# A change to a kernel

A Trainium2 kernel in raw Bass. Each change is traced through the code before it is run; then its result is given, and at the end why.

## The kernel

This version passes the check below. Parts that the changes do not touch are left out, as marked.

~~~python
from contextlib import ExitStack
import concourse.bass as bass
from concourse.bass import IndirectOffsetOnAxis
from concourse import mybir
F32 = mybir.dt.float32
F32R = mybir.dt.float32r
I32 = mybir.dt.int32
ALU = mybir.AluOpType
ACT = mybir.ActivationFunctionType
LN_EXP_SET = "natural_log_exp_and_others"
AX_X = mybir.AxisListType.X
P = 128
B = 8
HB = B // 2
D = 512
KT = D // P
T = B * P
HG = 4
G = 8
UNITS = G * B
E = 8
FH = 16
FD = D // FH
HALF = 512
EPS = 1e-5
WARM = 10
# ... lines 27 to 32 stand in the diff
def per_block(col, n):
# ... lines 34 to 36 left out
def newton_rsqrt(eng, sem, count, half, seed, tmp, out, three_halves):
    eng.tensor_tensor(tmp, seed, seed, ALU.mult).then_inc(sem, 1)
    eng.wait_ge(sem, count + 1)
    eng.tensor_tensor(tmp, tmp, half, ALU.mult).then_inc(sem, 1)
    eng.wait_ge(sem, count + 2)
    eng.tensor_tensor(tmp, three_halves[:, 0:tmp.shape[1]], tmp, ALU.subtract).then_inc(sem, 1)
    eng.wait_ge(sem, count + 3)
    return eng.tensor_tensor(out, seed, tmp, ALU.mult)
def layernorm_stats(dve, s, b, step, count):
# ... lines 46 to 68 stand in the diff
    def __init__(self, nc, ctx):
        self.nc, self.ctx, self.sems = nc, ctx, []
    def sb(self, name, shape, dt=F32):
        return self.ctx.enter_context(self.nc.sbuf_tensor(name, shape, dt))
    def sem(self, name):
        self.sems.append(self.nc.alloc_semaphore(name))
        return self.sems[-1]
    def clear_sems(self, sems=None):
        self.nc.clear_and_free_semaphores(self.sems if sems is None else sems)
        self.nc.all_engine_barrier()
def project_kv(nc, d, s):
    with ExitStack() as ctx:
# ... lines 81 to 99 left out
        bn, mv = s.bn, s.mv
# ... lines 101 to 103 left out
        xrstd = m.sb("xrstd1", [P, B])
        first_ld = [m.sem(f"first_ld{kt}") for kt in range(KT)]
# ... lines 106 to 112 stand in the diff
        w_hi_done, w_lo_done = m.sem("kvw_hi_done"), m.sem("kvw_lo_done")
# ... lines 114 to 123 left out
        xval_done, xln_ln, xseed_done = m.sem("xval1_done"), m.sem("xln1_ln"), m.sem("xseed1_done")
# ... lines 125 to 128 left out
        xT_ps = s.ps[5:7]
# ... lines 130 to 135 left out
        def _(sp):
            for kt in range(KT):
                sp.dma_start(ctx_raw[:, kt, 0:HALF], d.ctxT[:, kt, 0:HALF]).then_inc(first_ld[kt], 16)
                sp.dma_start(w_raw[:, 0, kt, :], d.kv_w[0][:, kt, :]).then_inc(first_ld[kt], 16)
            sp.dma_start(ctx_raw[:, :, HALF:T], d.ctxT[:, :, HALF:T]).then_inc(ctx_ld, 16)
            for dst, src in ((s.ident[:, :], d.ident), (qw[:, :], d.qw), (kw[:, :], d.kw),
                             (s.gates[:, 0:2], d.g_xattn), (s.gates[:, 2:4], d.g_ffn)):
# ... lines 143 to 148 stand in the diff
                if n:
                    sp.wait_ge(w_lo_done, KT * (n - 1))
                    src, ld = (d.kv_w[n], w_ld[n % 2]) if n < 5 else (d.wo[0, :, :, :], wo_ld)
                    sp.dma_start(w_raw[:, n % 2, :, :], src).then_inc(ld, 16)
# ... lines 153 to 160 left out
                if i == 3 * B + 2:
                    for q in range(2):
                        sp.wait_ge(kT_stored[q], 16 * (NK // 2))
                        sp.wait_ge(v_stored[q], 16 * (B // 2))
# ... lines 165 to 178 stand in the diff
                act.wait_ge(first_ld[kt], 32)
                act.activation(ctx_hi[:, kt, 0:HALF], ctx_raw[:, kt, 0:HALF], ACT.Copy).then_inc(ctx_hi_done, 1)
            act.wait_ge(ctx_ld, 16)
            for kt in range(KT):
                act.activation(ctx_hi[:, kt, HALF:T], ctx_raw[:, kt, HALF:T], ACT.Copy).then_inc(ctx_hi_done, 1)
# ... lines 184 to 341 left out
def attention(nc, d, s, block):
    with ExitStack() as ctx:
# ... lines 344 to 346 left out
        mv, xln2 = s.mv, s.hid
# ... lines 348 to 377 left out
        x_step, xval_done = m.sem("x1_step"), s.xval2_done
# ... lines 379 to 381 left out
        q_done, q_scaled = m.sem("q_done"), m.sem("q_scaled")
# ... lines 383 to 389 left out
        pv_done, oT_hi_done, oT_lo_done = m.sem("pv_done"), m.sem("oT_hi_done"), m.sem("oT_lo_done")
# ... lines 391 to 397 stand in the diff
        qT_ps, s_ps, pT_ps, oT_ps = s.ps[4], s.ps[5], s.ps[6], s.ps[7]
        def run(eng, stages):
            def step(g, odd, b):
                for stage, ahead in stages:
                    u = 8 * g + b + ahead
                    if not isinstance(u, int) or 0 <= u < UNITS:
                        stage(u, (b + ahead) % B, g + (b + ahead) // B, (odd + (b + ahead) // B) % 2)
            for b in range(2, B):
                step(-1, 1, b)
            for b in range(B):
                step(0, 0, b)
            with eng.Fori(0, (G - 2) // 2) as r:
                for b in range(B):
                    step(2 * r + 1, 1, b)
                for b in range(B):
                    step(2 * r + 2, 0, b)
            for b in range(B):
                step(G - 1, 1, b)
            for b in range(4):
                step(G, 0, b)
        @block.sync
        def _(sp):
# ... lines 420 to 438 left out
                sp.wait_ge(s.v_stored[q], 16 * B)
# ... lines 440 to 445 stand in the diff
            def oT_split(u, b, g, odd):
                act.wait_ge(pv_done, u + 1)
                reached(act, o_done, u)
                act.activation(oT_hi[:, :], oT_ps[:, :], ACT.Copy).then_inc(oT_hi_done, 1)
            def exps(u, b, g, odd):
# ... lines 451 to 456 left out
            def qT_copy(u, b, g, odd):
# ... lines 458 to 460 left out
            def pT_split(u, b, g, odd):
# ... lines 462 to 496 left out
            def seed_ln2(u, b, g, odd):
                if after(u, b, g, HB - 1):
                    act.wait_ge(xval_done, 1)
# ... lines 500 to 502 left out
            def copy_xT(u, b, g, odd):
                if after(u, b, g, HB - 1):
                    for n in (0, 1):
# ... lines 506 to 512 stand in the diff
            def v_split(u, b, g, odd):
# ... lines 514 to 559 left out
        def _(dve):
# ... lines 561 to 589 left out
            def pT_split(u, b, g, odd):
# ... lines 591 to 593 left out
            def accumulate(u, b, g, odd):
                dve.wait_ge(o_done, u + 1)
                reached(dve, acc_done, u)
                dve.scalar_tensor_tensor(out=s.x[:, b, :], in0=o_ps[b % 2][:, :], scalar=s.tgates[:, 0:1],
                                         in1=s.x[:, b, :], op0=ALU.mult, op1=ALU.add).then_inc(acc_done, 1)
            def x_stats(u, b, g, odd):
                if isinstance(g, int) and g == G - 1:
# ... lines 601 to 607 stand in the diff
                        dve.wait_ge(xT_done, n + 1)
                        dve.tensor_copy(s.xT2[:, :, n * P:(n + 1) * P], blocks(xT_ps[n][:, :])).then_inc(xT_copied[0], 1)
            def normalise_ln2(u, b, g, odd):
                if after(u, b, g, HB - 1):
                    dve.wait_ge(xrstd_done, 1)
                    dve.wait_ge(q_done, 8 * G - 8)
                    dve.wait_ge(o_done, 8 * G - 8)
# ... lines 615 to 620 left out
        def _(pe):
            def scores(u, b, g, odd):
# ... lines 623 to 640 left out
            def q_transpose(u, b, g, odd):
# ... lines 642 to 647 left out
            def p_transpose(u, b, g, odd):
# ... lines 649 to 653 left out
                last.then_inc(pT_done, 1)
# ... lines 655 to 660 stand in the diff
                    oh, ol = oT_hi[:, h * P:(h + 1) * P], oT_lo[:, h * P:(h + 1) * P]
# ... lines 662 to 664 left out
                last.then_inc(o_done, 1)
            def values(u, b, g, odd):
# ... lines 667 to 673 left out
# ... lines 674 to 680 stand in the diff
                        pe.wait_ge(xln_done[n // 2], n % 2 + 1)
                        for kt in range(KT):
# ... lines 683 to 691 stand in the diff
        mv, xval, xseed, xtmp, xrstd = s.mv, s.xval, s.xseed, s.xtmp, s.xrstd
        xshift = m.sb("xshift2", [P, B])
        hid, xln2 = s.hid, s.hid
        xT, yU, xg, yT = s.xT2, s.yU, s.xg, s.yT
        mT = s.mT
# ... lines 697 to 701 left out
        row, att, yval = m.sb("att_row", [P, B]), m.sb("att", [P, B]), m.sb("yval", [P, B])
        yln, yseed, ytmp, yrstd = (m.sb(n, [P, B]) for n in ("yln", "yseed", "ytmp", "yrstd"))
# ... lines 704 to 717 stand in the diff
        col_step = m.sem("col_step")
        y_done, x_done, xval3_done = m.sem("y_done"), m.sem("x2_done"), m.sem("xval3_done")
        bn_done, mv_done = m.sem("bn3_done"), m.sem("mv3_done")
        xln3_ln, xseed3_done, xrstd3_done = m.sem("xln3_ln"), m.sem("xseed3_done"), m.sem("xrstd3_done")
        newton3, xshift3_done, xln3_done = m.sem("newton3"), m.sem("xshift3_done"), m.sem("xln3_done")
        p_done, row_done, att_done = m.sem("pp_done"), m.sem("row_done"), m.sem("att_done")
# ... lines 724 to 739 stand in the diff
                        sp.wait_ge(xT_copied[1 - pair], 2)
# ... lines 741 to 766 stand in the diff
            act.activation(xseed[:, H1], xtmp[:, H1], ACT.Exp, scale=-0.5).then_inc(xseed_done, 1)
            def normalise2(b):
                act.activation(xln2[:, b, :], s.x[:, b, :], ACT.Identity, bias=xshift[:, b:b + 1],
                               scale=xrstd[:, b:b + 1]).then_inc(xln_done[2], 1)
            def copy_xT(b):
# ... lines 772 to 819 stand in the diff
            act.wait_ge(yval_done, 1)
            act.activation(yln[:, :], yval[:, :], ACT.Ln, scale=2.0).then_inc(yln_done, 1)
            act.wait_ge(yln_done, 1)
            act.activation(yseed[:, :], yln[:, :], ACT.Exp, scale=-0.5).then_inc(yseed_done, 1)
        @block.gpsimd
        def _(pool):
            def scale_ctx(bs):
# ... lines 827 to 840 stand in the diff
            def add_ctx(bs):
                for b in bs:
                    pool.wait_ge(ctx_scaled, b + 1)
                    pool.wait_ge(xln3_done, b + 1)
                    pool.tensor_tensor(s.x[:, b, :], s.x[:, b, :], ctx_res[:, b, :], ALU.add).then_inc(res_done, 1)
            for c in range(2):
                pool.wait_ge(xT_stored[c], 32)
                for jt in range(KT):
# ... lines 849 to 869 stand in the diff
                dve.wait_ge(z_done, b + 1)
                dve.tensor_copy(s.z[:, b, :], z_ps[b][:, :]).then_inc(z_copied[0], 1)
            def normalise2(b):
                dve.tensor_scalar(xln2[:, b, :], s.x[:, b, :], mv[:, b, 0:1], xrstd[:, b:b + 1],
                                  ALU.subtract, ALU.mult).then_inc(xln_done[1], 1)
            def copy_xT(b):
# ... lines 876 to 882 stand in the diff
            dve.tensor_tensor(s.tw[:, :], s.gn_w[:, :], s.tgates[:, 1:2], ALU.mult).then_inc(col_step, 1)
            dve.tensor_tensor(s.tb[:, :], s.gn_b[:, :], s.tgates[:, 1:2], ALU.mult).then_inc(col_step, 1)
            dve.wait_ge(xseed_done, 2)
            newton_rsqrt(dve, newton, 3, xval[:, H1], xseed[:, H1], xtmp[:, H1], xrstd[:, H1], s.c15)\
                .then_inc(xrstd_done, 1)
            dve.wait_ge(xrstd_done, 2)
# ... lines 889 to 919 stand in the diff
# ... lines 920 to 923 left out
# ... lines 924 to 932 stand in the diff
# ... lines 933 to 940 left out
            dve.tensor_tensor(yval[:, :], att[:, :], att[:, :], ALU.mult).then_inc(att_step, 1)
            dve.wait_ge(att_step, 2)
            dve.wait_ge(gvar_copied, 1)
            dve.tensor_tensor(yval[:, :], yval[:, :], s.gvar[:, :], ALU.mult).then_inc(att_step, 1)
# ... lines 945 to 951 left out
        def _(pe):
            def z_product(b):
                pe.matmul(z_ps[b][:, :], mT[:, :], s.ctx_nat[:, b, :], start=True, stop=True).then_inc(z_done, 1)
            def g_product(b):
                reached(pe, g_copied, b - 1)
                pe.matmul(g_ps[b % 2][:, :], s.wgT[:, :], s.ctx_nat[:, b, :], start=True, stop=True).then_inc(g_done, 1)
            def transpose_y(b):
                pe.wait_ge(yU_ld[0 if b < HB else b // 2 - 1], 16)
                reached(pe, x_done, b - 2)
                for kt in range(KT):
                    last = pe.transpose(y_ps[b % 3][:, kt * P:(kt + 1) * P],
                                        yU[:, kt, b * P:(b + 1) * P], s.ident[:, :])
                last.then_inc(y_done, 1)
            def p_product(b):
                pe.wait_ge(xln3_done, b + 1)
                if b in (2, 3):
                    pe.wait_ge(x_done, b + 5)
# ... lines 969 to 982 stand in the diff
                for kt in range(KT):
                    last = pe.transpose(xT_ps[b % 4][:, kt * P:(kt + 1) * P], xln2[:, b, kt * P:(kt + 1) * P],
                                        s.ident[:, :])
# ... lines 986 to 1037 stand in the diff
                p_product(b)
            pe.wait_ge(row_done, B)
            pe.matmul(att_ps[:, 0:B], s.group_mean[:, :], row[:, :], start=True, stop=True).then_inc(att_done, 1)
def experts(nc, d, s):
    with ExitStack() as ctx:
        m = Mem(nc, ctx)
        xln = s.g
        mv, xval, xseed = s.mv, s.xval, m.sb("xseed4", [P, B])
        xtmp, xrstd, xshift = m.sb("xtmp4", [P, B]), m.sb("xrstd4", [P, B]), m.sb("xshift4", [P, B])
# ... lines 1047 to 1058 left out
        fuller, tiles = m.sb("fuller", [P, E, B]), m.sb("tiles", [P, E])
# ... lines 1060 to 1074 left out
        bn_done, mv_done = m.sem("bn4_done"), m.sem("mv4_done")
        x3_done, xval_done, xshift_done = m.sem("x3_done"), m.sem("xval4_done"), m.sem("xshift4_done")
# ... lines 1077 to 1082 left out
        pos_done, tile_done, scattered = m.sem("pos_done"), m.sem("tile_done"), m.sem("scattered")
# ... lines 1084 to 1090 left out
        gathered, x_done, stored = [m.sem(f"gathered{b}") for b in range(B)], m.sem("x4_done"), m.sem("stored")
        xT_ps, logit_ps, rank_ps, hotT_ps = [s.ps[i] for i in (0, 1, 4, 5)], s.ps[2], s.ps[3], s.ps[4:6]
# ... lines 1093 to 1096 left out
        def run(eng, stages):
            def step(r, j):
                for stage, ahead in stages:
                    t = 2 * r + j + ahead
                    if not isinstance(t, int) or 0 <= t < SORTED:
                        stage(t, (j + ahead) % 2, r + (j + ahead) // 2)
            rounds = SORTED // 2
            for j in range(2):
                step(-1, j)
            for j in range(2):
                step(0, j)
            with eng.Fori(1, rounds - 1) as r:
                for j in range(2):
                    step(r, j)
            for k in range(5):
                step(rounds - 1 + k // 2, k % 2)
# ... lines 1113 to 1191 left out
        def _(pool):
# ... lines 1193 to 1213 left out
            for b in range(B):
                pool.indirect_dma_start(out=y_tok[:, b, :], out_offset=None, in_=d.sorted_y_rows,
                                        in_offset=IndirectOffsetOnAxis(ap=pos_i[:, b:b + 1], axis=0))\
                    .then_inc(gathered[b], 16)
        @block.vector
        def _(dve):
            dve.memset(gate_w[:, :, :], 0.0).then_inc(gate_w_set, 1)
            dve.memset(ones[:, :], 1.0).then_inc(ones_set, 1)
# ... lines 1222 to 1233 stand in the diff
                                  ALU.subtract, ALU.mult).then_inc(xln_done[1], 1)
# ... lines 1235 to 1399 left out
def flamingo(nc, a, out):
    d = Names()
    d.x = a["x"].rearrange("b t n -> t b n")
    d.ctx = a["ctx"].rearrange("b t n -> t b n")
# ... lines 1404 to 1409 left out
    d.perm_col = a["perm_col"]
    d.up, d.down = a["up_l"], a["down_l"]
    d.wt, d.wzT, d.wgT, d.wpT = a["wt"], a["wzT"], a["wgT"], a["wpT"]
    d.group_mean, d.gn_w, d.gn_b = a["group_mean"], a["gn_w"], a["gn_b"]
# ... lines 1414 to 1416 left out
    d.rows_before, d.upto = a["rows_before"], a["upto"].to_broadcast([P, E, E])
# ... lines 1418 to 1424 stand in the diff
    d.sorted_y_rows = d.sorted_y.rearrange("t p n -> (t p) n")
    d.v_scr = nc.dram_tensor("v_scr", (G, P, B, P), F32, kind="Internal").ap()
# ... lines 1427 to 1433 stand in the diff
        s.x = s.at("x_sb", [P, B, D], 0)
# ... lines 1435 to 1442 stand in the diff
        s.ident = m.sb("ident_sb", [P, P])
        s.gates, s.tgates = m.sb("gates", [P, 4]), m.sb("tgates", [P, 4])
        s.eps, s.eps_set = m.sb("eps", [P, 1]), m.sem("eps_set")
        s.c15, s.c15_set = m.sb("three_halves", [P, B]), m.sem("three_halves_set")
        s.bn, s.mv, s.xval = m.sb("bn", [P, B, 6]), m.sb("mv", [P, B, 2]), m.sb("xval", [P, B])
        s.xtmp, s.xseed, s.xrstd = m.sb("xtmp", [P, B]), m.sb("xseed", [P, B]), m.sb("xrstd", [P, B])
        s.wt, s.wzT, s.wgT, s.mT = (m.sb(n, [P, P]) for n in ("wt", "wzT", "wgT", "mT"))
        s.wpT, s.group_mean, s.perm_col = m.sb("wpT", [P, P]), m.sb("group_mean", [P, P]), m.sb("perm_col", [P, KT], I32)
        s.up, s.down = m.sb("up", [P, KT, P]), m.sb("down", [P, D])
# ... lines 1452 to 1457 stand in the diff
        s.xT2_copied = [m.sem(f"xT2_copied{i}") for i in range(2)]
# ... lines 1459 to 1468 left out
        Mem(nc, ctx).clear_sems(s.stage_sems)
# ... lines 1470 to 1476 left out
    wzT = np.zeros((P, P), np.float32)
# ... lines 1478 to 1520 left out
~~~

## The check

Each version is built for the chip and then run in the instruction-level simulator with its race detector on. The run must end, and the outputs must be finite and agree with the reference within bounds. A version can fail by a data race, a semaphore race, a deadlock, NaN or inf, wrong values, a read of memory that it has not written, or a refusal by the build. The simulator fills memory that was never written with NaN and refuses most reads of bytes that still belong to an earlier tile. The race detector takes semaphore waits and drains, with what follows from them, as order. Queue order serves between TensorE's matmuls and transposes, except in the row-tile case below; on another engine it does not order a compute instruction's write after an earlier compute instruction's read, whatever the distance. It also counts as data races, when nothing orders them, two engines on one PSUM bank and 32-partition quadrant, reads included; two matmuls from different row tiles of one tiling mode into one bank and quadrant; and two Pool instructions in which different Q7 cores both read or both write the same 16 partitions, the cores being counted from each operand's start partition. A wait on an engine's compute instruction covers its earlier compute instructions. Most reads of SBUF or PSUM bytes last written under another tensor's name are refused, padding included.

## Change 1, to the kernel above

~~~diff
--- before.py
+++ after.py
@@ -27,6 +27,9 @@
 WARM2 = 2
 SORTED = B + E - 1
 ARENA = 144 * 1024
+QTOK = 2 * P
+HALVES = ((0, HB), (HB, B))
+THIRDS = ((0, HB), (HB, HB + 2), (HB + 2, B))
 def reached(eng, sem, value):
     if not (isinstance(value, int) and value <= 0):
         eng.wait_ge(sem, value)
@@ -46,23 +49,22 @@
     dve.bn_stats(s.bn[:, b, :], s.x[:, b, :]).then_inc(step, 1)
     dve.wait_ge(step, count + 1)
     return dve.bn_aggr(s.mv[:, b, :], s.bn[:, b, :])
-def updates_with_stats(dve, s, update, updated, bn_done, mv_done, xval_done, lo=0, hi=B):
-    for i in range(lo, hi + 2):
-        if i < hi:
-            update(i).then_inc(updated, 1)
-        if lo + 1 <= i <= hi:
-            dve.wait_ge(updated, i)
-            dve.bn_stats(s.bn[:, i - 1, :], s.x[:, i - 1, :]).then_inc(bn_done, 1)
-        if i >= lo + 2:
-            dve.wait_ge(bn_done, i - 1)
-            dve.bn_aggr(s.mv[:, i - 2, :], s.bn[:, i - 2, :]).then_inc(mv_done, 1)
-        if i in (HB + 1, B + 1) and i > lo + 1:
-            layernorm_half_var(dve, s, mv_done, i - 1, i // B).then_inc(xval_done, 1)
+def updates_with_stats(dve, s, update, updated, bn_done, mv_done, xval_done, groups):
+    for lo, hi in groups:
+        for i in range(lo, hi + 2):
+            if i < hi:
+                update(i).then_inc(updated, 1)
+            if lo + 1 <= i <= hi:
+                dve.wait_ge(updated, i)
+                dve.bn_stats(s.bn[:, i - 1, :], s.x[:, i - 1, :]).then_inc(bn_done, 1)
+            if i >= lo + 2:
+                dve.wait_ge(bn_done, i - 1)
+                dve.bn_aggr(s.mv[:, i - 2, :], s.bn[:, i - 2, :]).then_inc(mv_done, 1)
+        layernorm_var(dve, s, mv_done, hi, slice(lo, hi)).then_inc(xval_done, 1)
 def negated_shift(dve, s, cols, rstd, shift):
     return dve.scalar_tensor_tensor(out=shift[:, cols], in0=s.mv[:, cols, 0], scalar=-1.0, in1=rstd[:, cols],
                                     op0=ALU.mult, op1=ALU.mult)
-def layernorm_half_var(dve, s, step, count, c=None):
-    cols = slice(0, B) if c is None else slice(c * HB, (c + 1) * HB)
+def layernorm_var(dve, s, step, count, cols):
     dve.wait_ge(step, count)
     return dve.tensor_scalar(s.xval[:, cols], s.mv[:, cols, 1], EPS, 0.5, ALU.add, ALU.mult)
 class Mem:
@@ -106,7 +108,7 @@
         ctx_ld = m.sem("ctx_ld")
         wo_ld = m.sem("wo0_ld")
         w_ld = [m.sem(f"kvw_ld{i}") for i in range(2)]
-        x_ld, mid_ld = m.sem("x_ld"), m.sem("mid_ld")
+        x_ld = m.sem("x_ld")
         small_ld = m.sem("small_ld")
         gates_ready = m.sem("gates_ready")
         ctx_hi_done, ctx_lo_done = m.sem("ctx_hi_done"), m.sem("ctx_lo_done")
@@ -143,6 +145,10 @@
                 sp.dma_start(dst, src).then_inc(small_ld, 16)
             sp.dma_start(w_raw[:, 1, :, :], d.kv_w[1]).then_inc(w_ld[1], 16)
             sp.dma_start(s.x[:, :, :], d.x).then_inc(x_ld, 16)
+            for dst, src in ((s.up[:, :, :], d.up), (s.down[:, :], d.down), (s.perm_col[:, :], d.perm_col),
+                             (s.wt[:, :], d.wt), (s.wzT[:, :], d.wzT), (s.wgT[:, :], d.wgT), (s.wpT[:, :], d.wpT),
+                             (s.group_mean[:, :], d.group_mean), (s.gn_w[:, :], d.gn_w), (s.gn_b[:, :], d.gn_b)):
+                sp.dma_start(dst, src).then_inc(s.mid_ld, 16)
             for i in range(NU):
                 w, b = divmod(i, B)
                 n = {0: 2, B - 2: 3, 2 * B - 2: 4, 3 * B - 2: 5}.get(i)
@@ -165,14 +171,9 @@
                     sp.dma_start(s.v_raw[:, :, :], d.v_scr[0]).then_inc(first_ld[0], 16)
                     sp.dma_start(s.kT[:, :], d.kT_scr[0]).then_inc(first_ld[1], 16)
                     sp.dma_start(s.mask[:, :], d.mask).then_inc(first_ld[2], 16)
-            for dst, src in ((s.up[:, :, :], d.up), (s.down[:, :], d.down), (s.perm_col[:, :], d.perm_col),
-                             (s.wt[:, :], d.wt), (s.wzT[:, :], d.wzT), (s.wgT[:, :], d.wgT), (s.wpT[:, :], d.wpT),
-                             (s.group_mean[:, :], d.group_mean), (s.gn_w[:, :], d.gn_w), (s.gn_b[:, :], d.gn_b)):
-                sp.dma_start(dst, src).then_inc(mid_ld, 16)
             for i in range(3):
                 sp.wait_ge(first_ld[i], 48)
             sp.wait_ge(wo_ld, 16)
-            sp.wait_ge(mid_ld, 160)
         @block.scalar
         def _(act):
             for kt in range(KT):
@@ -391,7 +392,7 @@
         o_done, acc_done = m.sem("o_done"), m.sem("acc_done")
         s.stage_sems = m.sems
         s.q_done, s.o_done, s.acc_done, s.pT_lo_done, s.oT_lo_done = q_done, o_done, acc_done, pT_lo_done, oT_lo_done
-        xT_ps = [s.ps[i] for i in (0, 1, 4, 5)]
+        xT_ps, z_ps = [s.ps[i] for i in (0, 1, 4, 5)], [s.ps[i] for i in (0, 3, 0, 1)]
         def after(u, b, g, last):
             return isinstance(g, int) and g == G - 1 and b == last
         q_ps, o_ps = s.ps[0:2], s.ps[2:4]
@@ -440,6 +441,10 @@
             loads(1)
             with sp.Fori(2, G) as g:
                 loads(g)
+            sp.wait_ge(q_done, 8 * G - 8)
+            sp.wait_ge(o_done, 8 * G - 8)
+            sp.dma_start(s.ctx_nat[:, :, :], d.ctx).then_inc(s.ctx_nat_ld, 16)
+            sp.wait_ge(o_done, UNITS)
         @block.scalar
         def _(act):
             act.wait_ge(qeps_set, 1)
@@ -506,7 +511,21 @@
                         act.wait_ge(xT_done, n + 1)
                         act.activation(s.xT2[:, :, n * P:(n + 1) * P], blocks(xT_ps[n][:, :]), ACT.Copy)\
                             .then_inc(xT_copied[1], 1)
-            run(act, [(oT_split, -2), (exps, 0), (qT_copy, 1), (pT_split, -1), (v_split, 2), (q_stats, 2), (seed_ln2, -3), (copy_xT, -6)]
+            def copy_z(*bs):
+                for n in bs:
+                    act.wait_ge(s.z_done, n + 1)
+                    act.activation(s.z[:, n, :], z_ps[n][:, :], ACT.Copy).then_inc(s.z_copied[1], 1)
+            def copy_z01(u, b, g, odd):
+                if after(u, b, g, B - 2):
+                    copy_z(0, 1)
+            def copy_z2(u, b, g, odd):
+                if after(u, b, g, B - 2):
+                    copy_z(2)
+            def copy_z3(u, b, g, odd):
+                if after(u, b, g, B - 1):
+                    copy_z(3)
+            run(act, [(oT_split, -2), (exps, 0), (copy_z01, 0), (qT_copy, 1), (pT_split, -1), (copy_z2, -1), (copy_z3, -1),
+                      (v_split, 2), (q_stats, 2), (seed_ln2, -3), (copy_xT, -6)]
                 + [(wq_split(kt), 7 - kt) for kt in range(KT)] + [(wo_split(h), 4 - h) for h in range(HG)])
         @block.gpsimd
         def _(pool):
@@ -601,7 +620,7 @@
                     dve.wait_ge(acc_done, u + 1)
                     layernorm_stats(dve, s, b, x_step, 2 * b).then_inc(x_step, 1)
                     if b % HB == HB - 1:
-                        layernorm_half_var(dve, s, x_step, 2 * (b + 1), b // HB).then_inc(xval_done, 1)
+                        layernorm_var(dve, s, x_step, 2 * (b + 1), slice(b + 1 - HB, b + 1)).then_inc(xval_done, 1)
             def copy_xT(u, b, g, odd):
                 if after(u, b, g, HB - 1):
                     for n in (2, 3):
@@ -655,6 +674,8 @@
             def o_proj(u, b, g, odd):
                 pe.wait_ge(oT_lo_done, u + 1)
                 reached(pe, acc_done, u - 1)
+                if after(u, b, g, B - 3):
+                    pe.wait_ge(s.z_copied[1], 2)
                 for h in range(HG):
                     if b == 0:
                         pe.wait_ge(wo_lo_done, 4 * g + h + 1)
@@ -674,7 +695,7 @@
                 pe.matmul(oT_ps[:, :], v_hi[:, b % 4, :], pT_lo[:, :], start=False, stop=True).then_inc(pv_done, 1)
             def transpose_x(u, b, g, odd):
                 if after(u, b, g, HB - 1):
-                    pe.wait_ge(q_scaled, UNITS)
+                    pe.wait_ge(s.z_copied[1], HB)
                     pe.wait_ge(qT_copied, UNITS)
                     pe.wait_ge(masked, UNITS)
                     for n in range(HB):
@@ -683,9 +704,27 @@
                             last = pe.transpose(xT_ps[n][:, kt * P:(kt + 1) * P], xln2[:, n, kt * P:(kt + 1) * P],
                                                 s.ident[:, :])
                         last.then_inc(xT_done, 1)
+            def z_product(n):
+                pe.matmul(z_ps[n][:, :], s.mT[:, :], s.ctx_nat[:, n, :], start=True, stop=True).then_inc(s.z_done, 1)
+            def z01(u, b, g, odd):
+                if after(u, b, g, B - 2):
+                    pe.wait_ge(s.ctx_nat_ld, 16)
+                    pe.wait_ge(q_scaled, u + 1)
+                    pe.wait_ge(acc_done, u - 2)
+                    z_product(0)
+                    z_product(1)
+            def z2(u, b, g, odd):
+                if after(u, b, g, B - 2):
+                    pe.wait_ge(s.z_copied[1], 1)
+                    z_product(2)
+            def z3(u, b, g, odd):
+                if after(u, b, g, B - 1):
+                    pe.wait_ge(q_scaled, UNITS)
+                    z_product(3)
+            pe.wait_ge(s.mid_ld, 16 * 10)
             pe.matmul(oT_ps[:, 0:P], s.wt[:, :], s.wzT[:, :], start=True, stop=True).then_inc(mT_done, 1)
-            run(pe, [(scores, 0), (q_proj, 2), (q_transpose, 1), (p_transpose, -1), (o_proj, -2), (values, -1),
-                     (transpose_x, -5)])
+            run(pe, [(scores, 0), (q_proj, 2), (z01, 0), (q_transpose, 1), (p_transpose, -1), (z3, -1), (o_proj, -2),
+                     (z2, -1), (values, -1), (transpose_x, -5)])
 def middle(nc, d, s, block):
     with ExitStack() as ctx:
         m = Mem(nc, ctx)
@@ -704,14 +743,14 @@
         xval_done, xln_ln, xseed_done = s.xval2_done, s.xln2_ln, s.xseed2_done
         newton, xrstd_done, xshift_done = s.xnewton2, s.xrstd2_done, m.sem("xshift2_done")
         xln_done, xT_done, xT_copied = s.xln2_done, s.xT2_done, s.xT2_copied
-        ctx_nat_ld = m.sem("ctx_nat_ld")
+        ctx_nat_ld = s.ctx_nat_ld
         xT_stored = [m.sem(f"xT2_stored{c}") for c in range(2)]
         gathered = [m.sem(f"xg_gathered{n}") for n in range(2 * KT)]
         up_done, gelu_done, down_done = m.sem("up_done"), m.sem("gelu_done"), m.sem("down_done")
         yT_copied = m.sem("yT_copied")
-        scattered = [m.sem(f"yT_scattered{c}") for c in range(2)]
+        scattered = [m.sem(f"yT_scattered{c}") for c in range(3)]
         yU_ld = [m.sem(f"yU_ld{i}") for i in range(3)]
-        z_done, z_copied = m.sem("z_done"), [m.sem(f"z_copied{i}") for i in range(2)]
+        z_done, z_copied = s.z_done, s.z_copied
         g_done, g_copied = m.sem("g_done"), m.sem("g_copied")
         zbn_done, zmv_done, gmean_done = m.sem("zbn_done"), m.sem("zmv_done"), m.sem("gmean_done")
         dev_step, gvar_done, gvar_copied = m.sem("dev_step"), m.sem("gvar_done"), m.sem("gvar_copied")
@@ -724,16 +763,27 @@
         att_step, yval_done = m.sem("att_step"), m.sem("yval_done")
         yln_done, yseed_done, yrstd_done = m.sem("yln_done"), m.sem("yseed_done"), m.sem("yrstd_done")
         res_done, ctx_scaled, centred = m.sem("res_done"), m.sem("ctx_scaled"), m.sem("centred")
-        xT_ps, z_ps = [s.ps[i] for i in (0, 1, 4, 5)], [s.ps[i] for i in (6, 7, 2, 3, 6, 7, 6, 7)]
-        up_ps, yT_ps, g_ps = s.ps[2:6], s.ps[0:2], s.ps[6:8]
+        xT_ps, z_ps = [s.ps[i] for i in (0, 1, 4, 5)], {4: s.ps[6], 5: s.ps[7], 6: s.ps[2], 7: s.ps[3]}
+        up_ps = [s.pairs[i] for i in (3, 1, 2)]
+        yT_ps, g_ps = s.ps[0:2], s.ps[6:8]
         y_ps, p_ps, sm_ps = [s.ps[i] for i in (0, 2, 3)], [s.ps[i] for i in (4, 5, 0, 2)], s.ps[1]
         att_ps = s.ps[6]
-        PACKS = 2 * KT
+        PACKS = 3 * KT
         H1 = slice(HB, B)
+        ZA, ZD = (4, 5), (6, 7)
+        def pack(k):
+            if k < KT:
+                return k, slice(0, HALF)
+            q, jt = divmod(k - KT, KT)
+            return jt, slice(HALF + q * QTOK, HALF + (q + 1) * QTOK)
+        def hidden(k, j):
+            if k < KT:
+                return hid[:, 4 * (k % 2) + 2 * j:4 * (k % 2) + 2 * j + 2, :]
+            return hid[:, 2 * (k % 4):2 * (k % 4) + 2, :].rearrange("p a (c n) -> p (a c) n", n=QTOK)[:, 2 * j:2 * j + 2, :]
+        def hidden_free(k):
+            return 0 if k < 2 else k - 1 if k < KT else (k - KT) // 2 + 3 if k < 2 * KT else k - 3
         @block.sync
         def _(sp):
-            sp.wait_ge(s.q_done, UNITS)
-            sp.dma_start(s.ctx_nat[:, :, :], d.ctx).then_inc(ctx_nat_ld, 16)
             for c in range(2):
                 for pair in range(2):
                     if c == 0:
@@ -741,26 +791,24 @@
                     else:
                         for i in range(2):
                             sp.wait_ge(xT_copied[i], 3 + pair)
-                    tok = slice(c * HALF + pair * 2 * P, c * HALF + (pair + 1) * 2 * P)
-                    sp.dma_start(d.xT_scr[c][:, pair * 2 * P:(pair + 1) * 2 * P].rearrange("(k p) n -> p k n", p=P),
+                    tok = slice(c * HALF + pair * QTOK, c * HALF + (pair + 1) * QTOK)
+                    sp.dma_start(d.xT_scr[c][:, pair * QTOK:(pair + 1) * QTOK].rearrange("(k p) n -> p k n", p=P),
                                  xT[:, :, tok]).then_inc(xT_stored[c], 16)
-            sp.wait_ge(scattered[0], 16 * KT)
-            sp.dma_start(yU[:, :, 0:HALF], d.yT_scr[0].rearrange("(k p) n -> p k n", p=P)).then_inc(yU_ld[0], 16)
-            sp.wait_ge(s.o_done, UNITS)
-            for e in (0, 1):
-                sp.dma_start(s.exp_w[:, e, :, :], d.exp_w[e]).then_inc(s.exp_ld, 16)
-            sp.wait_ge(scattered[1], 16 * KT)
-            for i in range(2):
-                sp.dma_start(yU[:, :, HALF + i * 2 * P:HALF + (i + 1) * 2 * P],
-                             d.yT_scr[1][:, i * 2 * P:(i + 1) * 2 * P].rearrange("(k p) n -> p k n", p=P))\
-                    .then_inc(yU_ld[1 + i], 16)
-            for e in (2, 3, 6, 7):
+            for c, (lo, hi) in enumerate(THIRDS):
+                sp.wait_ge(scattered[c], 16 * KT)
+                sp.dma_start(yU[:, :, lo * P:hi * P], d.yT_scr[c].rearrange("(k p) n -> p k n", p=P))\
+                    .then_inc(yU_ld[c], 16)
+            for e in (0, 1, 2, 3, 6, 7):
                 sp.dma_start(s.exp_w[:, e, :, :], d.exp_w[e]).then_inc(s.exp_ld, 16)
             sp.wait_ge(y_done, B)
             for e in (4, 5):
                 sp.dma_start(s.exp_w[:, e, :, :], d.exp_w[e]).then_inc(s.exp_ld, 16)
         @block.scalar
         def _(act):
+            def copy_z(b):
+                act.wait_ge(z_done, b + 1)
+                act.activation(s.z[:, b, :], z_ps[b][:, :], ACT.Copy).then_inc(z_copied[1], 1)
+            copy_z(4)
             act.wait_ge(xval_done, 2)
             act.activation(xtmp[:, H1], xval[:, H1], ACT.Ln, scale=2.0).then_inc(xln_ln, 1)
             act.wait_ge(xln_ln, 2)
@@ -772,48 +820,47 @@
                 act.wait_ge(xT_done, b + 1)
                 act.activation(xT[:, :, b * P:(b + 1) * P], blocks(xT_ps[b % 4][:, :]), ACT.Copy)\
                     .then_inc(xT_copied[1], 1)
-            def copy_z(b):
-                act.wait_ge(z_done, b + 1)
-                act.activation(s.z[:, b, :], z_ps[b][:, :], ACT.Copy).then_inc(z_copied[1], 1)
             def copy_g(b):
                 act.wait_ge(g_done, b + 1)
                 act.activation(s.g[:, b, :], g_ps[b % 2][:, :], ACT.Copy).then_inc(g_copied, 1)
             def seed3(c):
-                cols = slice(c * HB, (c + 1) * HB)
+                cols = slice(*THIRDS[c])
                 act.wait_ge(xval3_done, c + 1)
                 act.activation(xtmp[:, cols], xval[:, cols], ACT.Ln, scale=2.0).then_inc(xln3_ln, 1)
                 act.wait_ge(xln3_ln, c + 1)
                 act.activation(xseed[:, cols], xtmp[:, cols], ACT.Exp, scale=-0.5).then_inc(xseed3_done, 1)
             def normalise3(c):
                 act.wait_ge(xshift3_done, c + 1)
-                for b in range(c * HB, (c + 1) * HB):
+                for b in range(*THIRDS[c]):
                     reached(act, p_done, b - HB + 1)
                     act.activation(xln[:, b % HB, :], s.x[:, b, :], ACT.Identity, bias=xshift[:, b:b + 1],
                                    scale=xrstd[:, b:b + 1]).then_inc(xln3_done, 1)
+            copy_z(5)
             act.wait_ge(xshift_done, 1)
             normalise2(5)
             normalise2(7)
             copy_xT(5)
             copy_xT(7)
             act.preload_act_table(ACT.Gelu)
-            for n in range(PACKS):
-                reached(act, down_done, n - 1)
-                for i in range(HG):
-                    act.wait_ge(up_done, HG * n + i + 1)
-                    act.activation(hid[:, HG * (n % 2) + i, :], up_ps[i][:, :], ACT.Gelu).then_inc(gelu_done, 1)
+            for k in range(PACKS):
+                toks = pack(k)[1]
+                reached(act, down_done, hidden_free(k))
+                for j in range(2):
+                    act.wait_ge(up_done, 4 * k + 2 * j + 2)
+                    act.activation(hidden(k, j), up_ps[(2 * k + j) % 3][:, :, 0:toks.stop - toks.start], ACT.Gelu)\
+                        .then_inc(gelu_done, 1)
             act.preload_act_table_set(LN_EXP_SET)
-            for b in range(HB, B):
-                copy_z(b)
-            for b in range(3):
+            for b in range(5):
                 copy_g(b)
             seed3(0)
+            copy_g(5)
+            copy_g(6)
             normalise3(0)
-            copy_g(3)
-            copy_g(4)
+            copy_g(7)
             seed3(1)
-            for b in (5, 6, 7):
-                copy_g(b)
             normalise3(1)
+            seed3(2)
+            normalise3(2)
             act.wait_ge(col_step, 3)
             for b in range(B):
                 act.activation(s.z[:, b, :], s.z[:, b, :], ACT.Identity, bias=s.nmean[:, b:b + 1]).then_inc(centred, 1)
@@ -827,14 +874,14 @@
                 for b in bs:
                     pool.tensor_scalar(ctx_res[:, b, :], s.ctx_nat[:, b, :], s.tgates[:, 1:2], s.tb[:, 0:1],
                                        ALU.mult, ALU.add).then_inc(ctx_scaled, 1)
-            def scatter(n):
-                c, jt = divmod(n, KT)
-                pool.wait_ge(yT_copied, n + 1)
+            def scatter(c, jt):
+                lo, hi = THIRDS[c]
+                pool.wait_ge(yT_copied, c * KT + jt + 1)
                 pool.indirect_dma_start(out=d.yT_scr[c],
                                         out_offset=IndirectOffsetOnAxis(ap=s.perm_col[:, jt:jt + 1], axis=0),
-                                        in_=yT[:, jt, c * HALF:(c + 1) * HALF], in_offset=None).then_inc(scattered[c], 16)
+                                        in_=yT[:, jt, lo * P:hi * P], in_offset=None).then_inc(scattered[c], 16)
             def rstd3(c):
-                cols = slice(c * HB, (c + 1) * HB)
+                cols = slice(*THIRDS[c])
                 pool.wait_ge(xseed3_done, c + 1)
                 newton_rsqrt(pool, newton3, 3 * c, xval[:, cols], xseed[:, cols], xtmp[:, cols], xrstd[:, cols],
                              s.c15).then_inc(xrstd3_done, 1)
@@ -849,21 +896,25 @@
                     pool.indirect_dma_start(out=xg[:, jt, c * HALF:(c + 1) * HALF], out_offset=None, in_=d.xT_scr[c],
                                             in_offset=IndirectOffsetOnAxis(ap=s.perm_col[:, jt:jt + 1], axis=0))\
                         .then_inc(gathered[c * KT + jt], 16)
-            for n in range(KT):
-                scatter(n)
             pool.wait_ge(ctx_nat_ld, 16)
             pool.wait_ge(col_step, 2)
-            scale_ctx(range(HB))
-            for n in range(KT, PACKS):
-                scatter(n)
-            scale_ctx(range(HB, HB + 2))
+            for jt in range(KT):
+                scatter(0, jt)
+            scale_ctx(range(2))
+            for jt in range(KT):
+                scatter(1, jt)
+            for jt in range(KT):
+                scatter(2, jt)
+            scale_ctx(range(2, HB))
             rstd3(0)
-            scale_ctx(range(HB + 2, B))
-            add_ctx(range(3))
+            scale_ctx(range(HB, B))
+            add_ctx(range(2))
             rstd3(1)
+            add_ctx(range(2, 3))
+            rstd3(2)
             add_ctx(range(3, B))
             pool.wait_ge(yseed_done, 1)
-            newton_rsqrt(pool, newton3, 6, yval[:, :], yseed[:, :], ytmp[:, :], yrstd[:, :], s.c15).then_inc(yrstd_done, 1)
+            newton_rsqrt(pool, newton3, 9, yval[:, :], yseed[:, :], ytmp[:, :], yrstd[:, :], s.c15).then_inc(yrstd_done, 1)
         @block.vector
         def _(dve):
             def copy_z(b):
@@ -876,7 +927,7 @@
                 dve.wait_ge(xT_done, b + 1)
                 dve.tensor_copy(xT[:, :, b * P:(b + 1) * P], blocks(xT_ps[b % 4][:, :])).then_inc(xT_copied[0], 1)
             def z_stats(b):
-                dve.wait_ge(z_copied[b // HB], b % HB + 1)
+                dve.wait_ge(z_copied[0], b - 5) if b in ZD else dve.wait_ge(z_copied[1], b + 1)
                 dve.bn_stats(zbn[:, b, :], s.z[:, b, :]).then_inc(zbn_done, 1)
                 dve.wait_ge(zbn_done, b + 1)
                 dve.bn_aggr(s.zmv[:, b, :], zbn[:, b, :]).then_inc(zmv_done, 1)
@@ -889,31 +940,27 @@
             negated_shift(dve, s, H1, xrstd, xshift).then_inc(xshift_done, 1)
             normalise2(4)
             normalise2(6)
-            copy_z(0)
-            copy_z(1)
             copy_xT(4)
+            copy_z(6)
             copy_xT(6)
-            copy_z(2)
-            copy_z(3)
-            for b in range(HB):
-                z_stats(b)
-            for n in range(PACKS):
-                c, jt = divmod(n, KT)
-                dve.wait_ge(down_done, n + 1)
-                dve.tensor_copy(yT[:, jt, c * HALF:(c + 1) * HALF], yT_ps[n % 2][:, :]).then_inc(yT_copied, 1)
+            copy_z(7)
+            z_stats(0)
+            for k in range(PACKS):
+                jt, toks = pack(k)
+                dve.wait_ge(down_done, k + 1)
+                dve.tensor_copy(yT[:, jt, toks], yT_ps[k % 2][:, 0:toks.stop - toks.start]).then_inc(yT_copied, 1)
+                if k < B - 1:
+                    z_stats(k + 1)
             def update_x(b):
-                if b == HB + 2:
+                if b == HB:
                     shift(0)
                 dve.wait_ge(y_done, b + 1)
                 return dve.scalar_tensor_tensor(out=s.x[:, b, :], in0=y_ps[b % 3][:, :], scalar=s.tgates[:, 2:3],
                                                 in1=s.x[:, b, :], op0=ALU.mult, op1=ALU.add)
             def shift(c):
                 dve.wait_ge(xrstd3_done, c + 1)
-                negated_shift(dve, s, slice(c * HB, (c + 1) * HB), xrstd, xshift).then_inc(xshift3_done, 1)
-            updates_with_stats(dve, s, update_x, x_done, bn_done, mv_done, xval3_done, 0, HB)
-            for b in range(HB, B):
-                z_stats(b)
-            updates_with_stats(dve, s, update_x, x_done, bn_done, mv_done, xval3_done, HB, B)
+                negated_shift(dve, s, slice(*THIRDS[c]), xrstd, xshift).then_inc(xshift3_done, 1)
+            updates_with_stats(dve, s, update_x, x_done, bn_done, mv_done, xval3_done, THIRDS[:1])
             dve.wait_ge(gmean_done, 1)
             dve.tensor_copy(s.gmean[:, :], sm_ps[:, 0:B]).then_inc(dev_step, 1)
             dve.wait_ge(zmv_done, B)
@@ -924,9 +971,12 @@
             dve.tensor_tensor(dev[:, :], dev[:, :], dev[:, :], ALU.mult).then_inc(dev_step, 1)
             dve.wait_ge(dev_step, 3)
             dve.tensor_tensor(dev[:, :], dev[:, :], s.zmv[:, :, 1], ALU.add).then_inc(dev_step, 1)
+            updates_with_stats(dve, s, update_x, x_done, bn_done, mv_done, xval3_done, THIRDS[1:2])
+            updates_with_stats(dve, s, update_x, x_done, bn_done, mv_done, xval3_done, THIRDS[2:3])
+            shift(1)
             for b in range(B):
-                if b == 1:
-                    shift(1)
+                if b == 2:
+                    shift(2)
                 dve.wait_ge(p_done, b + 1)
                 reached(dve, row_done, b - 1)
                 dve.wait_ge(g_copied, b + 1)
@@ -969,14 +1019,13 @@
                 reached(pe, row_done, b - 3)
                 pe.matmul(p_ps[b % 4][:, :], s.wpT[:, :], xln[:, b % HB, :], start=True, stop=True)\
                     .then_inc(p_done, 1)
-            pe.wait_ge(ctx_nat_ld, 16)
             pe.wait_ge(s.pT_lo_done, UNITS)
-            z_product(0)
+            z_product(4)
             pe.wait_ge(s.oT_lo_done, UNITS)
-            z_product(1)
+            z_product(5)
             pe.wait_ge(s.acc_done, UNITS)
-            z_product(2)
-            z_product(3)
+            z_product(6)
+            z_product(7)
             for b in range(HB, B):
                 pe.wait_ge(xln_done[1 + b % 2], (b - HB) // 2 + (1 if b % 2 else 3))
                 pe.wait_ge(xT_copied[0 if b - HB >= 2 else 1], (b - HB) % 2 + 1)
@@ -986,52 +1035,49 @@
                 last.then_inc(xT_done, 1)
             for i in range(2):
                 pe.wait_ge(xT_copied[i], HB)
-            pe.wait_ge(z_copied[0], HB)
-            for n in range(PACKS + 1):
-                if n < PACKS:
-                    c, jt = divmod(n, KT)
-                    pe.wait_ge(gathered[n], 16)
+            pe.wait_ge(z_copied[1], HB + 2)
+            for k in range(PACKS + 1):
+                if k < PACKS:
+                    jt, toks = pack(k)
+                    pe.wait_ge(gathered[(k >= KT) * KT + jt], 16)
                     for i in range(HG):
-                        reached(pe, gelu_done, HG * (n - 1) + i + 1)
+                        if i % 2 == 0:
+                            reached(pe, gelu_done, 2 * k + i // 2 - 2)
+                            if k == 0 and i == 2:
+                                pe.wait_ge(z_copied[0], 2)
                         rows = slice(FD * i, FD * (i + 1))
-                        pe.matmul(up_ps[i][:, :], s.up[rows, jt, :], xg[rows, jt, c * HALF:(c + 1) * HALF],
-                                  start=True, stop=True).then_inc(up_done, 1)
-                if n >= 1:
-                    k = n - 1
-                    kt = k % KT
-                    pe.wait_ge(gelu_done, HG * (k + 1))
-                    reached(pe, yT_copied, k - 1)
+                        pe.matmul(up_ps[(2 * k + i // 2) % 3][:, i % 2, 0:toks.stop - toks.start], s.up[rows, jt, :],
+                                  xg[rows, jt, toks], start=True, stop=True).then_inc(up_done, 1)
+                if k:
+                    n = k - 1
+                    jt, toks = pack(n)
+                    pe.wait_ge(gelu_done, 2 * (n + 1))
+                    reached(pe, yT_copied, n - 1)
                     for i in range(HG):
-                        hh = HG * kt + i
-                        last = pe.matmul(yT_ps[k % 2][FD * i:FD * (i + 1), :], s.down[:, hh * FD:(hh + 1) * FD],
-                                         hid[:, HG * (k % 2) + i, :], start=True, stop=True)
+                        hh = HG * jt + i
+                        last = pe.matmul(yT_ps[n % 2][FD * i:FD * (i + 1), 0:toks.stop - toks.start],
+                                         s.down[:, hh * FD:(hh + 1) * FD], hidden(n, i // 2)[:, i % 2, :],
+                                         start=True, stop=True)
                     last.then_inc(down_done, 1)
-            pe.wait_ge(yT_copied, PACKS - 1)
+            for b in range(2):
+                g_product(b)
+            pe.wait_ge(yT_copied, PACKS)
             for b in range(HB):
                 transpose_y(b)
-            z_product(4)
-            z_product(5)
-            pe.wait_ge(z_copied[1], 1)
-            z_product(6)
-            pe.wait_ge(z_copied[1], 2)
-            z_product(7)
-            pe.wait_ge(z_copied[1], 4)
-            for b in range(3):
-                g_product(b)
-            pe.wait_ge(yT_copied, PACKS)
             pe.wait_ge(zmv_done, B)
             pe.matmul(sm_ps[:, 0:B], s.group_mean[:, :], s.zmv[:, :, 0], start=True, stop=True).then_inc(gmean_done, 1)
-            for b in range(HB, B):
-                transpose_y(b)
+            for b in range(2, 6):
+                g_product(b)
+            transpose_y(4)
+            transpose_y(5)
+            g_product(6)
             p_product(0)
-            g_product(3)
+            transpose_y(6)
+            transpose_y(7)
+            g_product(7)
             p_product(1)
-            g_product(4)
             p_product(2)
-            g_product(5)
             p_product(3)
-            g_product(6)
-            g_product(7)
             pe.wait_ge(dev_step, 4)
             pe.matmul(sm_ps[:, 256:256 + B], s.group_mean[:, :], dev[:, :], start=True, stop=True).then_inc(gvar_done, 1)
             for b in range(HB, B):
@@ -1222,12 +1268,12 @@
             for k in range(B):
                 dve.memset(steps[:, k:k + 1], float(P * k)).then_inc(ones_set, 1)
             def update_x(b):
-                if b == HB + 3:
+                if b == HB + 2:
                     dve.wait_ge(xrstd_done, 1)
                     negated_shift(dve, s, slice(0, HB), xrstd, xshift).then_inc(xshift_done, 1)
                 return dve.scalar_tensor_tensor(out=s.x[:, b, :], in0=s.z[:, b, :], scalar=s.a_col[:, b:b + 1],
                                                 in1=s.x[:, b, :], op0=ALU.mult, op1=ALU.add)
-            updates_with_stats(dve, s, update_x, x3_done, bn_done, mv_done, xval_done)
+            updates_with_stats(dve, s, update_x, x3_done, bn_done, mv_done, xval_done, HALVES)
             dve.wait_ge(xrstd_done, 2)
             for b in range(HB, B):
                 dve.tensor_scalar(xln[:, b, :], s.x[:, b, :], mv[:, b, 0:1], xrstd[:, b:b + 1],
@@ -1418,7 +1464,8 @@
     d.exp_b, d.exp_w = a["exp_b"], a["exp_w_l"]
     d.kT_scr = nc.dram_tensor("kT_scr", (G, P, T), F32, kind="Internal").ap()
     d.xT_scr = [nc.dram_tensor(f"xT_scr{c}", (D, HALF), F32, kind="Internal").ap() for c in range(2)]
-    d.yT_scr = [nc.dram_tensor(f"yT_scr{c}", (D, HALF), F32, kind="Internal").ap() for c in range(2)]
+    d.yT_scr = [nc.dram_tensor(f"yT_scr{c}", (D, (hi - lo) * P), F32, kind="Internal").ap()
+                for c, (lo, hi) in enumerate(THIRDS)]
     d.sorted_x = nc.dram_tensor("sorted_x", (SORTED, P, D), F32, kind="Internal").ap()
     d.sorted_y = nc.dram_tensor("sorted_y", (SORTED, P, D), F32, kind="Internal").ap()
     d.sorted_x_rows = d.sorted_x.rearrange("t p n -> (t p) n")
@@ -1427,7 +1474,8 @@
     with ExitStack() as ctx:
         m = Mem(nc, ctx)
         s = Names()
-        s.ps = [ctx.enter_context(nc.psum_tensor(f"bank{i}", [P, D], F32)) for i in range(8)]
+        s.pairs = [ctx.enter_context(nc.psum_tensor(f"banks{i}", [P, 2, D], F32)) for i in range(4)]
+        s.ps = [s.pairs[i // 2][:, i % 2, :] for i in range(8)]
         m.sb("arena", [P, ARENA // 4])
         arena = nc.sbuf_base - ARENA
         s.at = lambda name, shape, kb, dt=F32: nc.alloc_sbuf_tensor_at(name, shape, dt, offset=arena + 1024 * kb)
@@ -1435,8 +1483,8 @@
         s.xT_hi, s.xT_lo = s.at("xT_hi", [P, KT, T], 16, F32R), s.at("xT_lo", [P, KT, T], 32, F32R)
         s.w_hi, s.w_lo = s.at("w_hi", [P, 2, KT, D], 48, F32R), s.at("w_lo", [P, 2, KT, D], 64, F32R)
         s.w_raw = s.at("w_raw", [P, 2, KT, D], 128)
-        s.ctx_nat, s.z = s.at("ctx_nat", [P, B, D], 16), s.at("z", [P, B, D], 32)
-        s.hid, s.g = s.at("hid", [P, 2 * HG, HALF], 48), s.at("g_sb", [P, B, D], 64)
+        s.ctx_nat, s.z = s.at("ctx_nat", [P, B, D], 64), s.at("z", [P, B, D], 32)
+        s.hid, s.g = s.at("hid", [P, 2 * HG, HALF], 48), s.at("g_sb", [P, B, D], 16)
         s.xT2 = s.yU = s.at("xT2", [P, KT, T], 112)
         s.xg = s.yT = s.at("xg", [P, KT, T], 128)
         s.exp_w, s.exp_ld = s.at("exp_w", [P, E, KT, D], 80), m.sem("exp_ld")
@@ -1452,6 +1500,8 @@
         s.gn_w, s.gn_b, s.tw, s.tb = (m.sb(n, [P, 1]) for n in ("gn_w", "gn_b", "tw", "tb"))
         s.zmv, s.gmean, s.gvar = m.sb("zmv", [P, B, 2]), m.sb("gmean", [P, B]), m.sb("gvar", [P, B])
         s.nmean, s.a_col = m.sb("nmean", [P, B]), m.sb("a_col", [P, B])
+        s.ctx_nat_ld = m.sem("ctx_nat_ld")
+        s.mid_ld, s.z_done, s.z_copied = m.sem("mid_ld"), m.sem("z_done"), [m.sem(f"z_copied{i}") for i in range(2)]
         s.mT_copied, s.xval2_done, s.xln2_ln = m.sem("mT_copied"), m.sem("xval2_done"), m.sem("xln2_ln")
         s.xseed2_done, s.xnewton2, s.xrstd2_done = m.sem("xseed2_done"), m.sem("xnewton2"), m.sem("xrstd2_done")
         s.xln2_done, s.xT2_done = [m.sem(f"xln2_done{i}") for i in range(3)], m.sem("xT2_done")
~~~

### Trace

1. Hunks in order.
- Constants `QTOK`=256, `HALVES`, `THIRDS`.
- `updates_with_stats` takes groups; `layernorm_var` takes `cols`.
- `mid_ld` becomes `s.mid_ld`; its ten loads move early; `sp.wait_ge(mid_ld, 160)` is dropped and PE waits in attention.
- attention: `z_ps` = banks 0,3,0,1; SP loads `ctx_nat`; ACT `copy_z01/2/3`; PE `z01/z2/z3`; new waits in `o_proj` and `transpose_x`.
- middle: `z_ps` 4..7 = banks 6,7,2,3; `up_ps` = pairs 3,1,2; 12 packs; three scatters; reordered ACT, Pool, DVE, PE programs.
- experts: shift at b=6, `HALVES`.
- `yT_scr` three tensors; PSUM as four 2-bank tensors; `ctx_nat` moves to 64 KiB, `g_sb` to 16 KiB.

2. Attention schedule, u = 56+b at g=7, step index s = u − ahead.
PE: `z01` at s62; `z2` (u62) at s63, after `o_proj`(61); `z3` (u63) at s64, before `o_proj`(62); `transpose_x` (u59) at s64, last.
ACT: `copy_z01` s62, `copy_z2` s63, `copy_z3` s64, `copy_xT` s65.
Cycle? `z01` waits `q_scaled` 63, `acc_done` 60. acc 60 needs `o_proj`(59), issued at PE s61. `o_proj`(61) at s63 waits `z_copied[1]` 2, given at ACT s62. `transpose_x` waits 4, given at ACT s64, which needs `z3`, earlier in PE s64. The producer of `q_scaled` is left out. No cycle in the printed lines.

3. Attention banks.
z0, bank 0: last q use is u62, covered by `q_scaled` 63, taking the removed `q_scaled, UNITS` wait as the passing guard for banks 0/1.
z1, bank 3 = `o_ps[1]`: last user u59, read by `accumulate`, covered by `acc_done` 60. Next writer `o_proj`(61) waits `z_copied[1]` 2.
z2, bank 0 waits `z_copied[1]` 1. z3, bank 1 waits `q_scaled` 64.
`transpose_x` writes 0,1 after `z_copied[1]` 4, which also implies `q_scaled` 64 through z3. Closed.

4. SBUF names in attention. `ctx_nat` at 64..80 KiB overlays `w_lo`; its load waits `q_done` 56 and `o_done` 56, the same pair `normalise_ln2` uses before writing `hid` over `w_hi`. If the two slots alternate by group, group 7 reads one slot during u56..63. Does the load clobber it? `hid` covers all 16 KiB of `w_hi` but only rows 0..3 (8 KiB, slot 0) are written early; `ctx_nat` covers both slots of `w_lo` at once. Whether attention's `wq`/`wo` tiles live in `w_lo`, and in which slot layout, is in left-out lines (348–377); not decidable.
`s.z` at 32 KiB overlays `xT_lo`: `copy_z(0)` writes bytes 0..2 KiB, kt 0, tokens 0..511. z0 follows `q_scaled` 63, so `q_proj`(62) is done. `q_proj`(63) runs at s61; its completion is not covered by `q_scaled` 63, but `z_done` 1 is a PE instruction after it, and a wait covers earlier ones. Closed.
`s.mT` in `z01`: no `mT_copied` wait is printed; the copy's lines are left out, and the passing middle had none either, so ordering must come from early attention waits; not decidable.

5. `mid_ld`: PE waits 160 exactly for ten DMAs. Pool's use of `perm_col` follows `xT_stored` ← `xT_copied` ← `xT_done` ← PE. DVE's read of `gn_w` follows `acc` waits on `o_done` from PE. Ordered.

6. Middle z. z4 bank 6 after `pT_lo_done` 64, z5 bank 7 after `oT_lo_done` 64, z6/z7 banks 2,3 after `acc_done` 64. Copies: ACT gives `z_copied[1]` 5,6; DVE `z_copied[0]` 1,2. `z_stats`: b−5 = 1,2 for b=6,7; b+1 otherwise. Counts match.

7. Up products. `gelu_done` rises two per pack; gelu index m=2k+j uses pair slot m%3. Reuse needs gelu m−3 done, count m−2 = `2 * k + i // 2 - 2`. Match.
m0: banks 6,7 after `z_copied[1]` 6. m1: banks 2,3 after `z_copied[0]` 2. m2: banks 4,5 after `xT_copied` 4 each. The four row tiles go to four different banks within a pack. Across packs: pack 0 uses 6,7,2,3; pack 1 uses 4,5,6,7, with the gelu wait ordering row tile 2 after row tile 0 in bank 6. Closed. The Gelu read of two banks is a dim step of one 2 KiB bank inside the tensor row; the Trainium skill's Advanced Engine Details page states trn2 reads several banks in one instruction.

8. `hidden_free`. k=2,3: counts 1,2 (packs 0,1). k=4,5: rows 0-1, 2-3, last pack 2, count 3: (0)//2+3=3, 3. k=6,7: count 4. k=8: pack 4, count 5 = k−3. Correct. First gelus over `xln2`: `up_done` follows the transposes on PE.

9. `yT` aliases `xg`: copy k writes `yT[:, jt, toks]` after `down_done` k+1, after the up of that range; ranges are disjoint. Scatter(c,jt) waits `yT_copied` c·4+jt+1 = pack index+1. `yU` over `xT2`: `xT_stored` reads are waited by Pool before gathers, which precede scatters on Pool... for `yU_ld[0]`, `scattered[0]` follows Pool's `xT_stored[1]` wait. Closed.

10. g products. `g_product(0,1)` write banks 6,7. Last up use of pair 3 is m=21; PE waited `gelu_done` 24 for the last down. `copy_g` writes `g_sb` at 16 KiB over `xT_hi`, long read. `transpose_y` banks 0,2,3 after `yT_copied` 12 and gelu 24; `sm_ps` bank 1 likewise.

11. Tail cycle test. PE: g2..g5 need `g_copied` 1..4; y4 needs `x_done` 2; g6 needs 5; p0 needs `xln3_done` 1; y6,y7; g7 needs 6... ACT: g0..4, seed3(0), g5, g6, normalise3(0), g7. p0 follows g6 on PE; fine. `shift(0)` comes at `update_x(4)`, after DVE's gmean copy and dev steps; left-out lines 920–923 sit there. Pool: rstd3(0), then `add_ctx(0,1)`, rstd3(1), add 2, rstd3(2). normalise3(1) b=4 needs `p_done` 1, b=5 needs 2; p1 follows g7, y7 (`x_done` 5, `yU_ld[2]`). DVE: shift(1), rows 0,1, shift(2) needs rstd3(2) ← seed3(2) ← normalise3(1) ← shift(1), p 2. Fine. p4.. follow gvar; p6 needs normalise3(2) (`p_done` 3,4). No cycle.

12. Bank 1 `sm_ps`: gmean copy precedes `dev_step` 4, then gvar matmul. p banks: p0 bank 4, p2 bank 0 waits `x_done` 7 (y6), p3 bank 2 waits 8 (y7). `att_ps` bank 6 after `row_done` 8, each needing `g_copied`. Closed.

13. Write-after-read on stats. `xval[4:6]` group 1 write: earlier readers are `newton_rsqrt` on DVE for H1, ordered by `xrstd_done` 2. `xshift[4:6]` write vs `normalise2(5,7)` on ACT: covered via `xrstd3_done` ← ACT seed3. `mv` reads by `normalise2(4,6)` precede awaited DVE instructions. `newton3` counts 0,3,6,9 match. `xln_done`/`x` reads by ACT `normalise2` before `update_x(5)`: `y_done` ← PE waited `xln_done`.

14. `exp_w` at 80 KiB, 8 KiB each: e4,5 overlay `yU` (after `y_done` 8); e6,7 overlay `yT`, after `scattered` 0..2. e0..3 follow `o_done` 64 on SP. Experts: shift at b=6 waits `xrstd_done` 1, needing `xval_done` 1, now issued before i=4; closed.

15. Weighing. No printed line yields a fault. The riskiest new access is the early `ctx_nat` load over `w_lo`, guarded by `q_done`/`o_done` at 8·G−8, the pair the passing code uses for the neighbouring overlay; its full closure lies in unseen layout. Next is z1 in bank 3, closed by `pe.wait_ge(s.z_copied[1], 2)`. The forecast is a pass, with a data race the likeliest alternative.

Verdict before the run: it passes the check (chance of passing: 62 in 100).

### Result

The version passed the check. It also gave the right result on a Trainium2 chip.

## Why change 1 passed

A near version failed with a data race:

~~~text
PsumBankConflict: PSUM bank conflict (core 0): PE WRITE(bank6) and the earlier PE WRITE(bank6) both use PSUM bank 6, partitions 0-31, and nothing orders them: the earlier instruction is PE instruction #3018 and engine PE is only synchronized with PE instructions through #3017. PSUM collision: two Tensor Engine matmuls from different row tiles (stationary operands at SBUF partitions 0 and 32, tiling mode 32x128) write the same PSUM bank quadrant (partitions 0-127 and 0-127) without ordering. The PE array runs different row tiles of one tiling mode concurrently; on trn2 this is NRT error 1004 (PSUM_COLLISION) at 4 or more fp32 columns per matmul and silently wrong sums at 1-2 columns.
[cut]
~~~

From that version to this one (the hunks that bear on the fault; 2 others are left out):

~~~diff
--- before.py
+++ after.py
@@ -765,13 +765,22 @@
         res_done, ctx_scaled, centred = m.sem("res_done"), m.sem("ctx_scaled"), m.sem("centred")
         xT_ps, z_ps = [s.ps[i] for i in (0, 1, 4, 5)], {4: s.ps[6], 5: s.ps[7], 6: s.ps[2], 7: s.ps[3]}
-        up_ps = [[s.ps[i] for i in pair] for pair in ((6, 7), (2, 3), (4, 5))]
+        up_ps = [s.pairs[i] for i in (3, 1, 2)]
         yT_ps, g_ps = s.ps[0:2], s.ps[6:8]
         y_ps, p_ps, sm_ps = [s.ps[i] for i in (0, 2, 3)], [s.ps[i] for i in (4, 5, 0, 2)], s.ps[1]
         att_ps = s.ps[6]
-        PACKS = 4 * KT
+        PACKS = 3 * KT
         H1 = slice(HB, B)
         ZA, ZD = (4, 5), (6, 7)
         def pack(k):
-            return (k // 2, k % 2) if k < 2 * KT else ((k - 2 * KT) % KT, 2 + (k - 2 * KT) // KT)
+            if k < KT:
+                return k, slice(0, HALF)
+            q, jt = divmod(k - KT, KT)
+            return jt, slice(HALF + q * QTOK, HALF + (q + 1) * QTOK)
+        def hidden(k, j):
+            if k < KT:
+                return hid[:, 4 * (k % 2) + 2 * j:4 * (k % 2) + 2 * j + 2, :]
+            return hid[:, 2 * (k % 4):2 * (k % 4) + 2, :].rearrange("p a (c n) -> p (a c) n", n=QTOK)[:, 2 * j:2 * j + 2, :]
+        def hidden_free(k):
+            return 0 if k < 2 else k - 1 if k < KT else (k - KT) // 2 + 3 if k < 2 * KT else k - 3
         @block.sync
         def _(sp):
@@ -835,8 +844,10 @@
             act.preload_act_table(ACT.Gelu)
             for k in range(PACKS):
-                reached(act, down_done, k - 3)
+                toks = pack(k)[1]
+                reached(act, down_done, hidden_free(k))
                 for j in range(2):
-                    act.wait_ge(up_done, HG * k + 2 * j + 2)
-                    act.activation(hid[:, 2 * (k % 4) + j, :], up_ps[k % 3][j][:, :], ACT.Gelu).then_inc(gelu_done, 1)
+                    act.wait_ge(up_done, 4 * k + 2 * j + 2)
+                    act.activation(hidden(k, j), up_ps[(2 * k + j) % 3][:, :, 0:toks.stop - toks.start], ACT.Gelu)\
+                        .then_inc(gelu_done, 1)
             act.preload_act_table_set(LN_EXP_SET)
             for b in range(5):
@@ -1026,24 +1037,25 @@
                 pe.wait_ge(xT_copied[i], HB)
             pe.wait_ge(z_copied[1], HB + 2)
-            for k in range(PACKS + 2):
+            for k in range(PACKS + 1):
                 if k < PACKS:
-                    jt, q = pack(k)
-                    pe.wait_ge(gathered[q // 2 * KT + jt], 16)
-                    reached(pe, gelu_done, 2 * (k - 2))
-                    if k == 1:
-                        pe.wait_ge(z_copied[0], 2)
+                    jt, toks = pack(k)
+                    pe.wait_ge(gathered[(k >= KT) * KT + jt], 16)
                     for i in range(HG):
+                        if i % 2 == 0:
+                            reached(pe, gelu_done, 2 * k + i // 2 - 2)
+                            if k == 0 and i == 2:
+                                pe.wait_ge(z_copied[0], 2)
                         rows = slice(FD * i, FD * (i + 1))
-                        pe.matmul(up_ps[k % 3][i // 2][:, i % 2 * QTOK:(i % 2 + 1) * QTOK], s.up[rows, jt, :],
-                                  xg[rows, jt, q * QTOK:(q + 1) * QTOK], start=True, stop=True).then_inc(up_done, 1)
-                if k >= 2:
-                    n = k - 2
-                    jt, q = pack(n)
+                        pe.matmul(up_ps[(2 * k + i // 2) % 3][:, i % 2, 0:toks.stop - toks.start], s.up[rows, jt, :],
+                                  xg[rows, jt, toks], start=True, stop=True).then_inc(up_done, 1)
+                if k:
+                    n = k - 1
+                    jt, toks = pack(n)
                     pe.wait_ge(gelu_done, 2 * (n + 1))
                     reached(pe, yT_copied, n - 1)
                     for i in range(HG):
                         hh = HG * jt + i
-                        last = pe.matmul(yT_ps[n % 2][FD * i:FD * (i + 1), 0:QTOK], s.down[:, hh * FD:(hh + 1) * FD],
-                                         hid[:, 2 * (n % 4) + i // 2, i % 2 * QTOK:(i % 2 + 1) * QTOK],
+                        last = pe.matmul(yT_ps[n % 2][FD * i:FD * (i + 1), 0:toks.stop - toks.start],
+                                         s.down[:, hh * FD:(hh + 1) * FD], hidden(n, i // 2)[:, i % 2, :],
                                          start=True, stop=True)
                     last.then_inc(down_done, 1)
@@ -1463,5 +1475,6 @@
         m = Mem(nc, ctx)
         s = Names()
-        s.ps = [ctx.enter_context(nc.psum_tensor(f"bank{i}", [P, D], F32)) for i in range(8)]
+        s.pairs = [ctx.enter_context(nc.psum_tensor(f"banks{i}", [P, 2, D], F32)) for i in range(4)]
+        s.ps = [s.pairs[i // 2][:, i % 2, :] for i in range(8)]
         m.sb("arena", [P, ARENA // 4])
         arena = nc.sbuf_base - ARENA
~~~

The tightest place is the four up matmuls of a pack in `middle`. `rows = slice(FD * i, FD * (i + 1))` with FD = 32 puts `s.up[rows, jt, :]` at partitions 0, 32, 64, 96: four row tiles. The rule, in the message and in the Trainium skill's page "PSUM — Partial Sum Buffer": different row tiles of one tiling mode may not write one bank and quadrant without synchronisation, even at disjoint columns; PE queue order does not count.

The near version wrote `up_ps[k % 3][i // 2][:, i % 2 * QTOK:(i % 2 + 1) * QTOK]`, so i = 0 and i = 1 shared bank 6 with no wait between them. That matches the message (bank 6, stationary partitions 0 and 32); #3018 is likely i = 0 of pack 0. No chip run of that version is shown.

The passing version makes `i % 2` a bank index: `up_ps[(2 * k + i // 2) % 3][:, i % 2, ...]` over the two-bank `s.pairs`. Pack 0 uses banks 6, 7, 2, 3. Bank 6 passes to row tile 2 at k = 1, i = 2 only after `reached(pe, gelu_done, 2 * k + i // 2 - 2)` = 1, a Gelu that waited for `up_done` 2.

The trace in hindsight. Step 7 decided it: one bank per row tile within a pack, and the `gelu_done` wait before a bank passes to another row tile. Step 15 ranked the `ctx_nat` load as riskiest and did not name the row-tile banks, where the near version broke. Steps 2 and 3 (producer and reach of `q_scaled`), 4 (layout under `w_lo`, order of `s.mT`, which `hid` rows are written early) and 11 rested on left-out lines; step 15 leaned on what the passing code does. Step 13 omitted ACT's `Ln` read of `xval[:, H1]`, covered by `dve.wait_ge(xseed_done, 2)`. The race detector's pass settles the `w_lo` and `s.mT` doubts for the check.

To carry over. When matmuls with K = 32 slices from different start partitions are repacked into PSUM, list the bank of each row tile: two row tiles of one tiling mode in one bank and quadrant need a semaphore chain or an explicit drain between them, and separate columns do not replace it.
